# A change to a kernel

A Trainium2 kernel in raw Bass. Each change is traced through the code before it is run; then its result is given, and at the end why.

## The inputs

From the reference program:

~~~python
kernel_name = 'mk_dlrm_tower_d1_rec_r8_5e5980'
~~~

The reference program's inputs, by name, type and shape:

~~~text
r_dense_features: float32 [2048, 128]
ids: int32 [2048, 26]
tbl_0: float32 [1000, 128]
tbl_1: float32 [1250, 128]
tbl_2: float32 [12500, 128]
tbl_3: float32 [125000, 128]
tbl_4: float32 [1000, 128]
tbl_5: float32 [1000, 128]
tbl_6: float32 [12500, 128]
tbl_7: float32 [1250, 128]
tbl_8: float32 [1000, 128]
tbl_9: float32 [12500, 128]
tbl_10: float32 [12500, 128]
tbl_11: float32 [12500, 128]
tbl_12: float32 [1250, 128]
tbl_13: float32 [1000, 128]
tbl_14: float32 [12500, 128]
tbl_15: float32 [1250, 128]
tbl_16: float32 [12500, 128]
tbl_17: float32 [1000, 128]
tbl_18: float32 [12500, 128]
tbl_19: float32 [1250, 128]
tbl_20: float32 [1250, 128]
tbl_21: float32 [1250, 128]
tbl_22: float32 [1250, 128]
tbl_23: float32 [1000, 128]
tbl_24: float32 [1250, 128]
tbl_25: float32 [1000, 128]
W_top1: float32 [607, 512]
b_top1: float32 [512]
W_top2: float32 [512, 256]
b_top2: float32 [256]
W_top3: float32 [256, 1]
~~~

## The kernel

This version passes the check below.

~~~python
from contextlib import ExitStack
import concourse.bass as bass
from concourse import mybir
P = 128
ALU = mybir.AluOpType
ACT = mybir.ActivationFunctionType
F32 = mybir.dt.float32
I32 = mybir.dt.int32
F16 = mybir.dt.float16
U32 = mybir.dt.uint32
F32R = mybir.dt.float32r
SPREAD = (5, 6, 9, 24, 26)
def dlrm_tower(nc, dense, ids, tables, w1, w1_laid, b1, w2, b2, w3, out):
    B, D = dense.shape
    F = len(tables)
    N = F + 1
    H1, H2 = w1.shape[1], w2.shape[1]
    M1, M2 = H1 // P, H2 // P
    L2 = M1 * M2
    PAIRS = N * (N - 1) // 2
    R = 2 * P
    ROUNDS = B // R
    assert D == P and B % (2 * R) == 0 and w1.shape[0] == 2 * D + PAIRS
    PASSES = ROUNDS // 2
    Q = 4
    QS = P // Q
    J = N - 1
    JG = -(-J // Q)
    jcount = [min(JG, J - g * JG) for g in range(Q)]
    HALF = QS // 2
    ACT_Q = 3
    NA, ND = ACT_Q * Q + 1, (Q - ACT_Q) * Q
    rest = [f for f in range(N) if f not in SPREAD]
    groups = []
    for f in rest:
        g = groups[-1] if groups else None
        if g and len(g) < 4 and (len(g) == 1 or f - g[-1] == g[1] - g[0]):
            g.append(f)
        else:
            groups.append([f])
    NG = len(groups)
    X = len(SPREAD)
    V = tables[SPREAD[0] - 1].shape[0]
    KT = 8
    KP = V // KT
    assert V == KP * KT and KP <= P and all(tables[f - 1].shape[0] == V for f in SPREAD)
    KH = KT // 2
    PLACES = 6
    EARLY = 3
    assert X <= PLACES
    at_place = {k: k for k in range(X)}
    with ExitStack() as ctx:
        def sb(name, shape, dt=F32):
            return ctx.enter_context(nc.sbuf_tensor(name, shape, dt))
        def ps(name, shape):
            return ctx.enter_context(nc.psum_tensor(name, shape, F32))
        def sem(name):
            return ctx.enter_context(nc.semaphore(name))
        ident = sb("ident", [P, P])
        ones = sb("ones", [P, P])
        idx = [sb(f"idx{v}", [P, F], I32) for v in range(4)]
        rows = [sb(f"rows{u}", [P, len(rest), D]) for u in range(2)]
        vecs = [sb(f"vecs{s}", [P, 2, P, N]) for s in range(2)]
        inter = sb("inter", [P, JG + 1, P])
        x_hi = sb("x_hi", [P, JG + 1, R], F32R)
        x_lo = sb("x_lo", [P, JG + 1, R], F32R)
        w_hi = sb("w_hi", [P, JG + 1, H1], F32R)
        w_lo = sb("w_lo", [P, JG + 1, H1], F32R)
        w2_sb = sb("w2_sb", [P, M1, H2])
        w3_sb = sb("w3_sb", [P, M2])
        b1_sb = sb("b1_sb", [P, M1])
        b2_sb = sb("b2_sb", [P, M2])
        h1_sb = sb("h1_sb", [P, M1, R])
        h2_sb = sb("h2_sb", [P, M2, R])
        y_sb = sb("y_sb", [P, B // P])
        y_rows = sb("y_rows", [B // P, P])
        ids_all = h1_sb[:, 0:2, :].rearrange("p m r -> p (m r)")[:, 0:B // P * F].bitcast(I32).rearrange(
            "p (t f) -> p t f", f=F)
        w_dense2 = sb("w_dense2", [P, H1])
        ids_f = w_dense2[:, 0:B // P * X].rearrange("p (t k) -> p t k", k=X)
        ids_t = sb("ids_t", [X, B], F16)
        pick_f = inter[0:X, 0:X, :]
        pick = sb("pick", [X, X, P], F16)
        row_of_i = sb("row_of_i", [P, KT], I32)
        row_of = sb("row_of", [P, KT])
        stage = [sb(f"stage{s}", [P, KT * D]) for s in range(2)]
        WP = KT * D // H1
        N_PIECES = X + (JG + 1) // WP
        assert KT * D % H1 == 0 and (JG + 1) % WP == 0
        t_hi = sb("t_hi", [P, X, KT, D], F32R)
        t_lo = sb("t_lo", [P, X, KT, D], F32R)
        def piece(n, hi):
            if n < X:
                return (t_hi if hi else t_lo)[0:KP, n].rearrange("p t d -> p (t d)")
            a = (n - X) * WP
            return (w_hi if hi else w_lo)[:, a:a + WP, :].rearrange("p j n -> p (j n)")
        def staged_piece(n):
            return stage[n % 2][0:KP] if n < X else stage[n % 2][:]
        onehot = [sb(f"onehot{h}", [P, KH, R], F32R) for h in range(2)]
        vec_ps = [ps(f"vec_ps{k}", [P, 512]) for k in range(2)]
        dots_ps = ps("dots_ps", [P, 2, 512])
        h1_ps = ps("h1_ps", [P, M1 // 2, R])
        h2_ps = ps("h2_ps", [P, M2, R])
        ids_ps = ps("ids_ps", [P, 512])
        fetch_ps = ps("fetch_ps", [P, 512])
        ones_set = sem("ones_set")
        ident_made = sem("ident_made")
        picks_zero = sem("picks_zero")
        picks_made = sem("picks_made")
        picks_cast = sem("picks_cast")
        rows_counted = sem("rows_counted")
        rows_cast = sem("rows_cast")
        ids_in = sem("ids_in")
        ids_cast = sem("ids_cast")
        ids_turned = sem("ids_turned")
        ids_ready = sem("ids_ready")
        staged = [sem(f"staged{s}") for s in range(2)]
        hi_made = sem("hi_made")
        lo_made = sem("lo_made")
        pads_zero = sem("pads_zero")
        dense_w_in = sem("dense_w_in")
        mlp_w_in = sem("mlp_w_in")
        dense_w_sum = sem("dense_w_sum")
        x_hi_made = sem("x_hi_made")
        x_lo_made = sem("x_lo_made")
        idx_in = [sem(f"idx_in{v}") for v in range(4)]
        dense_in = [sem(f"dense_in{u}") for u in range(2)]
        gathered = [[sem(f"gathered{u}_{k}") for k in range(NG)] for u in range(2)]
        tiles_begun = sem("tiles_begun")
        transposed = sem("transposed")
        vecs_by_act = sem("vecs_by_act")
        vecs_by_dve = sem("vecs_by_dve")
        ids_spread = sem("ids_spread")
        compared = sem("compared")
        onehot_used = sem("onehot_used")
        fetched = sem("fetched")
        dots_done = sem("dots_done")
        inter_by_act = sem("inter_by_act")
        inter_by_dve = sem("inter_by_dve")
        h1_done = sem("h1_done")
        relu1_done = sem("relu1_done")
        h2_done = sem("h2_done")
        relu2_done = sem("relu2_done")
        y_done = sem("y_done")
        y_kept = sem("y_kept")
        y_turned = sem("y_turned")
        y_ready = sem("y_ready")
        out_written = sem("out_written")
        def groups_of(tiles):
            return (tiles + 2) * NG
        def items(i, r):
            if isinstance(i, int) and 2 * i + r + 1 == ROUNDS:
                return {}
            return {place: (k, i * (2 * X) + (r + 1) * X + k) for place, k in at_place.items()}
        def passes(eng, step):
            step((0, 0), None)
            with eng.Fori(0, PASSES - 1) as i:
                step((i, 1), (i, 0))
                step((i + 1, 0), (i, 1))
            step((PASSES - 1, 1), (PASSES - 1, 0))
            step(None, (PASSES - 1, 1))
        block = ctx.enter_context(nc.Block())
        @block.sync
        def _(sp):
            def load_idx(i, v):
                sp.dma_start(idx[v][:], ids[bass.ds(i * (4 * P) + v * P, P), :]).then_inc(idx_in[v], 16)
            def load_dense(i, v):
                u = v % 2
                sp.dma_start(rows[u][:, 0, :], dense[bass.ds(i * (4 * P) + v * P, P), :]).then_inc(dense_in[u], 16)
            load_idx(0, 0)
            sp.dma_start(ids_all, ids.rearrange("(t p) f -> p t f", p=P)).then_inc(ids_in, 16)
            for v in range(1, 4):
                load_idx(0, v)
            for v in range(2):
                load_dense(0, v)
            for n in range(N_PIECES):
                if n == X:
                    sp.wait_ge(ids_turned, 4)
                    sp.dma_start(w_dense2[:], w1[D + PAIRS:2 * D + PAIRS, :]).then_inc(dense_w_in, 16)
                if n >= 2:
                    sp.wait_ge(hi_made, n - 1)
                    sp.wait_ge(lo_made, n - 1)
                if n < X:
                    src = tables[SPREAD[n] - 1].rearrange("(p t) d -> p (t d)", t=KT)
                else:
                    src = w1_laid[:, (n - X) * WP * H1:(n - X + 1) * WP * H1]
                sp.dma_start(staged_piece(n), src).then_inc(staged[n % 2], 16)
                if n == 1:
                    with nc.allow_non_contiguous_dma(reason="a few hundred numbers, once"):
                        sp.dma_start(b1_sb[:], b1.rearrange("(m p) -> p m", p=P)).then_inc(mlp_w_in, 16)
                        sp.dma_start(b2_sb[:], b2.rearrange("(m p) -> p m", p=P)).then_inc(mlp_w_in, 16)
                        sp.dma_start(w3_sb[:], w3.rearrange("(m p) o -> p (m o)", p=P)).then_inc(mlp_w_in, 16)
                    sp.dma_start(w2_sb[:], w2.rearrange("(m p) n -> p m n", p=P)).then_inc(mlp_w_in, 16)
            def refill(i, v, more):
                sp.wait_ge(transposed, i * (4 * NG) + groups_of(v + 1))
                load_dense(*((i, v + 2) if v < 2 else (i + 1, v - 2)))
                if more:
                    load_idx(i + 1, v)
            with sp.Fori(0, PASSES - 1) as i:
                for v in range(4):
                    refill(i, v, True)
            for v in range(2):
                refill(PASSES - 1, v, False)
            sp.wait_ge(y_ready, 1)
            sp.dma_start(out.rearrange("(t p) o -> t (p o)", p=P), y_rows[:]).then_inc(out_written, 16)
            sp.wait_ge(out_written, 16)
        @block.gpsimd
        def _(pool):
            def gather_tile(v):
                for k, group in enumerate(groups):
                    for f in group:
                        if f:
                            nc.gpsimd.indirect_dma_start(
                                out=rows[v % 2][:, rest.index(f), :], out_offset=None, in_=tables[f - 1][:, :],
                                in_offset=bass.IndirectOffsetOnAxis(ap=idx[v][:, f - 1:f].bitcast(U32), axis=0),
                            ).then_inc(gathered[v % 2][k], 16)
            pool.iota(row_of_i[:], pattern=[[1, KT]], base=0, channel_multiplier=KT).then_inc(rows_counted, 1)
            pool.memset(ones[:], 1.0).then_inc(ones_set, 1)
            pool.memset(pick_f, 0.0).then_inc(picks_zero, 1)
            pool.wait_ge(ones_set, 1)
            pool.affine_select(out=ident[:], in_=ones[:], compare_op=ALU.is_equal, fill=0.0, base=0,
                               pattern=[[-1, P]], channel_multiplier=1).then_inc(ident_made, 1)
            pool.wait_ge(picks_zero, 1)
            pool.affine_select(out=pick_f, in_=pick_f, compare_op=ALU.not_equal, fill=1.0, base=0,
                               pattern=[[-1, X], [0, P]], channel_multiplier=1).then_inc(picks_made, 1)
            with pool.Fori(0, PASSES) as i:
                for v in range(4):
                    pool.wait_ge(idx_in[v], i * 16 + 16)
                    pool.wait_ge(transposed, i * (4 * NG) + groups_of(v - 1))
                    pool.sem_inc(tiles_begun, 1)
                    gather_tile(v)
        @block.tensor
        def _(pe):
            def transpose_rows(i, v, layer2_of=None):
                u = v % 2
                for k, group in enumerate(groups):
                    kk = v * NG + k
                    n_gathers = len([f for f in group if f])
                    pe.wait_ge(gathered[u][k], i * (32 * n_gathers) + (v // 2 + 1) * 16 * n_gathers)
                    if k == 0:
                        pe.wait_ge(dense_in[u], i * 32 + (v // 2 + 1) * 16)
                    freed = vecs_by_dve if kk % 2 else vecs_by_act
                    pe.wait_ge(freed, i * (2 * NG) + kk // 2 + 1)
                    for s, f in enumerate(group):
                        last = pe.transpose(vec_ps[kk % 2][:, s * P:(s + 1) * P], rows[u][:, rest.index(f), :],
                                            ident[:])
                    last.then_inc(transposed, 1)
                    if layer2_of:
                        layer2(*layer2_of, range(k * L2 // NG, (k + 1) * L2 // NG))
            def dots(i, v):
                end = (v + 1) * NG
                vs = vecs[v // 2][:, v % 2]
                pe.wait_ge(vecs_by_act, i * (2 * NG) + (end + 1) // 2 + 1)
                pe.wait_ge(vecs_by_dve, i * (2 * NG) + end // 2 + 1)
                if v % 2 == 0:
                    pe.wait_ge(fetched, i * (2 * X) + (v // 2 + 1) * X)
                for b in range(P):
                    q, n = b // QS, b % QS
                    o = (n % HALF) * J
                    last = pe.matmul(dots_ps[q * 32:q * 32 + N, n // HALF, o:o + J], vs[:, b, :],
                                     vs[:, b, 1:N], start=True, stop=True)
                last.then_inc(dots_done, 1)
            def spread_ids(round_, k):
                pe.matmul(ids_ps[:, 0:R], pick[:, k, :], ids_t[:, bass.ds(round_ * R, R)],
                          start=True, stop=True).then_inc(ids_spread, 1)
            def fetch(k, m, for_round):
                pe.wait_ge(compared, m * 2 + 2)
                if not (isinstance(m, int) and m == 0):
                    pe.wait_ge(fetched, m)
                for h in range(2):
                    for t in range(KH):
                        for part in (t_hi, t_lo):
                            last = pe.matmul(fetch_ps[:, 0:R], part[0:KP, k, h * KH + t, :], onehot[h][0:KP, t, :],
                                             start=(h == 0 and t == 0 and part is t_hi),
                                             stop=(h == 1 and t == KH - 1 and part is t_lo))
                    last.then_inc(onehot_used, 1)
                    if h == 0 and k < X - 1:
                        spread_ids(for_round, k + 1)
            def place(i, v, n):
                work = items(i, v // 2)
                if (v % 2) * 3 + n in work:
                    k, m = work[(v % 2) * 3 + n]
                    fetch(k, m, i * 2 + v // 2 + 1)
            def layer1(i, r, half):
                if half == 0:
                    pe.wait_ge(lo_made, N_PIECES)
                    pe.wait_ge(x_lo_made, i * 4 + (r + 1) * 2)
                    pe.wait_ge(y_kept, i * 2 + r + 1)
                else:
                    pe.wait_ge(relu1_done, i * (2 * M1) + r * M1 + M1 // 2)
                for m in range(M1 // 2):
                    c0 = (half * (M1 // 2) + m) * P
                    for jj in range(JG + 1):
                        w_h, w_l = w_hi[:, jj, c0:c0 + P], w_lo[:, jj, c0:c0 + P]
                        pe.matmul(h1_ps[:, m, :], w_h, x_hi[:, jj, :], start=(jj == 0), stop=False)
                        pe.matmul(h1_ps[:, m, :], w_h, x_lo[:, jj, :], start=False, stop=False)
                        last = pe.matmul(h1_ps[:, m, :], w_l, x_hi[:, jj, :], start=False, stop=(jj == JG))
                last.then_inc(h1_done, 1)
            def layer2(i, r, some):
                for n in some:
                    m, k = n // M1, n % M1
                    if n == 0:
                        pe.wait_ge(relu1_done, i * (2 * M1) + (r + 1) * M1)
                    last = pe.matmul(h2_ps[:, m, :], w2_sb[:, k, m * P:(m + 1) * P],
                                     h1_sb[:, k, :], start=(k == 0), stop=(k == M1 - 1))
                    if n == L2 - 1:
                        last.then_inc(h2_done, 1)
            def layer3(i, r):
                pe.wait_ge(relu2_done, i * (2 * M2) + (r + 1) * M2)
                for t in range(2):
                    for k in range(M2):
                        last = pe.matmul(h1_ps[:, 0, t:t + 1], h2_sb[:, k, t * P:(t + 1) * P], w3_sb[:, k:k + 1],
                                         start=(k == 0), stop=(k == M2 - 1))
                last.then_inc(y_done, 1)
            pe.wait_ge(ident_made, 1)
            pe.wait_ge(ids_cast, X)
            for n, bank in enumerate((vec_ps[0], vec_ps[1], ids_ps, fetch_ps)):
                for t in range(4):
                    last = pe.transpose(bank[0:X, t * P:(t + 1) * P], ids_f[:, 4 * n + t, :], ident[:])
                last.then_inc(ids_turned, 1)
            pe.wait_ge(ids_ready, 4)
            pe.wait_ge(picks_cast, 1)
            pe.sem_inc(transposed, groups_of(0))
            def fetch_first(items_):
                for k in items_:
                    pe.wait_ge(hi_made, k + 1)
                    pe.wait_ge(lo_made, k + 1)
                    fetch(k, k, 0)
            def step(now, prev):
                if now:
                    i, v = now[0], now[1] * 2
                if now and not prev:
                    spread_ids(0, 0)
                    fetch_first(range(EARLY))
                    transpose_rows(i, v)
                    fetch_first(range(EARLY, X))
                    spread_ids(1, 0)
                elif now:
                    if items(*now):
                        spread_ids(i * 2 + now[1] + 1, 0)
                    transpose_rows(i, v)
                if prev:
                    layer1(*prev, 0)
                if now:
                    place(i, v, 0)
                if prev:
                    layer1(*prev, 1)
                if now:
                    dots(i, v)
                    place(i, v, 1)
                    transpose_rows(i, v + 1, prev)
                    place(i, v, 2)
                else:
                    layer2(*prev, range(L2))
                if prev:
                    layer3(*prev)
                if now:
                    place(i, v + 1, 0)
                    dots(i, v + 1)
                    place(i, v + 1, 1)
                    place(i, v + 1, 2)
            pe.wait_ge(mlp_w_in, 64)
            passes(pe, step)
            pe.wait_ge(y_kept, ROUNDS + 1)
            pe.transpose(h2_ps[0:B // P, 0, 0:P], y_sb[:], ident[:]).then_inc(y_turned, 1)
        def copy_vecs(eng, copy, i, v, k, done):
            kk = v * NG + k
            group = groups[k]
            n = len(group)
            step = group[1] - group[0] if n > 1 else 1
            eng.wait_ge(transposed, i * (4 * NG) + groups_of(0) + kk + 1)
            copy(vecs[v // 2][:, v % 2, :, group[0]:group[-1] + 1:step].rearrange("p b f -> p f b"),
                 vec_ps[kk % 2][:, 0:n * P].rearrange("p (f b) -> p f b", f=n)).then_inc(done, 1)
        def copy_inter(copy, q, g, done):
            n = jcount[g]
            src = dots_ps[q * 32:q * 32 + N, :, 0:HALF * J].rearrange(
                "p h (s j) -> p j h s", j=J)[:, g * JG:g * JG + n]
            dst = inter[g * 32:g * 32 + N, 0:n, q * QS:(q + 1) * QS].rearrange("p j (h s) -> p j h s", h=2)
            copy(dst, src).then_inc(done, 1)
        @block.scalar
        def _(act):
            def copy_fetched(slot, k, m):
                act.wait_ge(onehot_used, m * 2 + 2)
                nc.scalar.copy(vecs[slot][:, :, :, SPREAD[k]],
                               fetch_ps[:, 0:R].rearrange("p (t b) -> p t b", t=2)).then_inc(fetched, 1)
            def place(i, v, n):
                work = items(i, v // 2)
                if (v % 2) * 3 + n in work:
                    k, m = work[(v % 2) * 3 + n]
                    copy_fetched((v // 2 + 1) % 2, k, m)
            act.sem_inc(vecs_by_act, 1)
            def split(n):
                act.wait_ge(staged[n % 2], 16 * (n // 2 + 1))
                if n == N_PIECES - 1:
                    act.wait_ge(dense_w_sum, 1)
                nc.scalar.copy(piece(n, True), staged_piece(n)).then_inc(hi_made, 1)
            for n in range(X + 2):
                if n < X:
                    split(n)
                if 2 <= n < EARLY + 2:
                    copy_fetched(0, n - 2, n - 2)
            def take_vectors(i, v):
                for k in range(NG):
                    if (v * NG + k) % 2 == 0:
                        copy_vecs(act, nc.scalar.copy, i, v, k, vecs_by_act)
            def take_products(i, v):
                act.wait_ge(dots_done, i * 4 + v + 1)
                if not (isinstance(i, int) and i == 0 and v == 0):
                    act.wait_ge(x_lo_made, i * 4 + v)
                for q in range(ACT_Q):
                    if q == 2:
                        place(i, v, 1)
                    for g in range(Q):
                        copy_inter(nc.scalar.copy, q, g, inter_by_act)
                nc.scalar.copy(inter[:, JG, :], vecs[v // 2][:, v % 2, :, 0]).then_inc(inter_by_act, 1)
                act.wait_ge(inter_by_act, i * (4 * NA) + (v + 1) * NA)
                act.wait_ge(inter_by_dve, i * (4 * ND) + (v + 1) * ND)
                nc.scalar.copy(x_hi[:, :, (v % 2) * P:(v % 2 + 1) * P], inter[:]).then_inc(x_hi_made, 1)
            def rectify(i, r, what):
                if what < 2:
                    act.wait_ge(h1_done, i * 4 + r * 2 + what + 1)
                    for m in range(M1 // 2):
                        k = what * (M1 // 2) + m
                        nc.scalar.activation(h1_sb[:, k, :], h1_ps[:, m, :], ACT.Relu,
                                             bias=b1_sb[:, k:k + 1]).then_inc(relu1_done, 1)
                else:
                    act.wait_ge(h2_done, i * 2 + r + 1)
                    for m in range(M2):
                        nc.scalar.activation(h2_sb[:, m, :], h2_ps[:, m, :], ACT.Relu,
                                             bias=b2_sb[:, m:m + 1]).then_inc(relu2_done, 1)
            def step(now, prev):
                if now:
                    i, v = now[0], now[1] * 2
                    take_vectors(i, v)
                    if not prev:
                        for k in range(EARLY, X):
                            copy_fetched(0, k, k)
                if prev:
                    rectify(*prev, 0)
                if now:
                    place(i, v, 0)
                if prev:
                    rectify(*prev, 1)
                if now:
                    take_products(i, v)
                    take_vectors(i, v + 1)
                if prev:
                    rectify(*prev, 2)
                if now:
                    place(i, v, 2)
                    place(i, v + 1, 0)
                    if not prev:
                        for n in range(X, N_PIECES):
                            split(n)
                    take_products(i, v + 1)
                    place(i, v + 1, 2)
            act.wait_ge(mlp_w_in, 64)
            act.wait_ge(pads_zero, 1)
            passes(act, step)
        @block.vector
        def _(dve):
            def compare(m):
                dve.wait_ge(ids_spread, m + 1)
                for h in range(2):
                    if not (isinstance(m, int) and m == 0):
                        dve.wait_ge(onehot_used, m * 2 - 1 + h)
                    dve.tensor_tensor(
                        onehot[h][0:KP], ids_ps[0:KP, 0:R].rearrange("p (o r) -> p o r", o=1).to_broadcast([KP, KH, R]),
                        row_of[0:KP, h * KH:(h + 1) * KH].rearrange("p (t o) -> p t o", o=1).to_broadcast([KP, KH, R]),
                        ALU.is_equal).then_inc(compared, 1)
            def place(i, v, n):
                work = items(i, v // 2)
                if (v % 2) * 3 + n in work:
                    k, m = work[(v % 2) * 3 + n]
                    if k < X - 1:
                        compare(m + 1)
            dve.sem_inc(vecs_by_dve, 1)
            dve.sem_inc(y_kept, 1)
            dve.wait_ge(ids_in, 16)
            for k, f in enumerate(SPREAD):
                dve.tensor_copy(ids_f[:, :, k], ids_all[:, :, f - 1]).then_inc(ids_cast, 1)
            dve.wait_ge(rows_counted, 1)
            dve.tensor_copy(row_of[:], row_of_i[:]).then_inc(rows_cast, 1)
            dve.wait_ge(picks_made, 1)
            dve.tensor_copy(pick[:], pick_f).then_inc(picks_cast, 1)
            for n, bank in enumerate((vec_ps[0], vec_ps[1], ids_ps, fetch_ps)):
                dve.wait_ge(ids_turned, n + 1)
                dve.tensor_copy(ids_t[:, n * 512:(n + 1) * 512], bank[0:X, :]).then_inc(ids_ready, 1)
            dve.wait_ge(rows_cast, 1)
            dve.wait_ge(picks_cast, 1)
            dve.memset(inter[:], 0.0).then_inc(pads_zero, 1)
            def split(n):
                dve.wait_ge(hi_made, n + 1)
                dve.tensor_tensor(piece(n, False), staged_piece(n), piece(n, True).bitcast(F32),
                                  ALU.subtract).then_inc(lo_made, 1)
            for k in range(X):
                split(k)
                if k < EARLY:
                    compare(k)
            def split_weights():
                for n in range(X, N_PIECES):
                    if n == N_PIECES - 1:
                        dve.wait_ge(dense_w_in, 16)
                        dve.wait_ge(staged[n % 2], 16 * (n // 2 + 1))
                        dense_part = stage[n % 2][:, (WP - 1) * H1:WP * H1]
                        dve.tensor_tensor(dense_part, dense_part, w_dense2[:], ALU.add).then_inc(dense_w_sum, 1)
                    split(n)
            def take_vectors(i, v):
                for k in range(NG):
                    if (v * NG + k) % 2 == 1:
                        copy_vecs(dve, dve.tensor_copy, i, v, k, vecs_by_dve)
            def take_products(i, v):
                dve.wait_ge(dots_done, i * 4 + v + 1)
                for q in range(ACT_Q, Q):
                    for g in range(Q):
                        copy_inter(dve.tensor_copy, q, g, inter_by_dve)
                place(i, v, 1)
                dve.wait_ge(x_hi_made, i * 4 + v + 1)
                mine = slice((v % 2) * P, (v % 2 + 1) * P)
                dve.tensor_tensor(x_lo[:, :, mine], inter[:], x_hi[:, :, mine].bitcast(F32),
                                  ALU.subtract).then_inc(x_lo_made, 1)
            def step(now, prev):
                if now:
                    i, v = now[0], now[1] * 2
                    if prev and items(*now):
                        compare(items(*now)[0][1])
                    take_vectors(i, v)
                    if not prev:
                        for m in range(EARLY, X + 1):
                            compare(m)
                    place(i, v, 0)
                    take_products(i, v)
                    take_vectors(i, v + 1)
                    place(i, v, 2)
                if prev:
                    dve.wait_ge(y_done, prev[0] * 2 + prev[1] + 1)
                    dve.tensor_copy(y_sb[:, bass.ds(prev[0] * 4 + prev[1] * 2, 2)],
                                    h1_ps[:, 0, 0:2]).then_inc(y_kept, 1)
                if now:
                    place(i, v + 1, 0)
                    if not prev:
                        split_weights()
                    take_products(i, v + 1)
                    place(i, v + 1, 2)
            passes(dve, step)
            dve.wait_ge(y_turned, 1)
            dve.tensor_copy(y_rows[:], h2_ps[0:B // P, 0, 0:P]).then_inc(y_ready, 1)
TABLES = [f"tbl_{f}" for f in range(26)]
INPUTS = ["r_dense_features", "ids", *TABLES, "W_top1", "b_top1", "W_top2", "b_top2", "W_top3"]
def lay_out_w1(w1):
    import numpy as np
    n, d, quadrants = 27, 128, 4
    places = -(-(n - 1) // quadrants)
    laid = np.zeros((128, places + 1, w1.shape[1]), w1.dtype)
    for i in range(n - 1):
        for j in range(i + 1, n):
            g, jj = divmod(j - 1, places)
            laid[32 * g + i, jj] = w1[d + i * n - i * (i + 1) // 2 + j - i - 1]
    laid[:, places] = w1[:d]
    return laid.reshape(128, -1)
def kernel(**inputs):
    import numpy as np
    import concourse.bacc as bacc
    from concourse.bass_utils import run_bass_kernel_spmd
    nc = bacc.Bacc("TRN2", target_bir_lowering=False, num_devices=1)
    given = {name: np.ascontiguousarray(inputs[name]) for name in INPUTS}
    given["W_top1_laid"] = lay_out_w1(given["W_top1"])
    arrays, aps = {}, {}
    for name, a in given.items():
        arrays[f"in_{name}"] = a
        aps[name] = nc.dram_tensor(f"in_{name}", a.shape, mybir.dt.from_np(a.dtype), kind="ExternalInput").ap()
    batch = aps["r_dense_features"].shape[0]
    out = nc.dram_tensor("out", (batch, 1), F32, kind="ExternalOutput").ap()
    dlrm_tower(nc, aps["r_dense_features"], aps["ids"], [aps[t] for t in TABLES], aps["W_top1"],
               aps["W_top1_laid"], aps["b_top1"], aps["W_top2"], aps["b_top2"], aps["W_top3"], out)
    r = run_bass_kernel_spmd(nc, [arrays], core_ids=[0])
    return r.results[0]["out"]
~~~

## The check

Each version is built for the chip and then run in the instruction-level simulator with its race detector on. The run must end, and the outputs must be finite and agree with the reference within bounds. A version can fail by a data race, a semaphore race, a deadlock, NaN or inf, wrong values, a read of memory that it has not written, or a refusal by the build. The simulator fills memory that was never written with NaN and refuses most reads of bytes that still belong to an earlier tile.

## Change 1, to the kernel above

~~~diff
--- before.py
+++ after.py
@@ -413,6 +413,7 @@
                     for g in range(Q):
                         copy_inter(nc.scalar.copy, q, g, inter_by_act)
                 nc.scalar.copy(inter[:, JG, :], vecs[v // 2][:, v % 2, :, 0]).then_inc(inter_by_act, 1)
+            def split_input(i, v):
                 act.wait_ge(inter_by_act, i * (4 * NA) + (v + 1) * NA)
                 act.wait_ge(inter_by_dve, i * (4 * ND) + (v + 1) * ND)
                 nc.scalar.copy(x_hi[:, :, (v % 2) * P:(v % 2 + 1) * P], inter[:]).then_inc(x_hi_made, 1)
@@ -444,6 +445,7 @@
                 if now:
                     take_products(i, v)
                     take_vectors(i, v + 1)
+                    split_input(i, v)
                 if prev:
                     rectify(*prev, 2)
                 if now:
@@ -453,6 +455,7 @@
                         for n in range(X, N_PIECES):
                             split(n)
                     take_products(i, v + 1)
+                    split_input(i, v + 1)
                     place(i, v + 1, 2)
             act.wait_ge(mlp_w_in, 64)
             act.wait_ge(pads_zero, 1)
@@ -511,10 +514,13 @@
                         copy_vecs(dve, dve.tensor_copy, i, v, k, vecs_by_dve)
             def take_products(i, v):
                 dve.wait_ge(dots_done, i * 4 + v + 1)
+                if not (isinstance(i, int) and i == 0 and v == 0):
+                    dve.wait_ge(x_lo_made, i * 4 + v)
                 for q in range(ACT_Q, Q):
                     for g in range(Q):
                         copy_inter(dve.tensor_copy, q, g, inter_by_dve)
                 place(i, v, 1)
+            def split_input(i, v):
                 dve.wait_ge(x_hi_made, i * 4 + v + 1)
                 mine = slice((v % 2) * P, (v % 2 + 1) * P)
                 dve.tensor_tensor(x_lo[:, :, mine], inter[:], x_hi[:, :, mine].bitcast(F32),
@@ -532,6 +538,7 @@
                     take_products(i, v)
                     take_vectors(i, v + 1)
                     place(i, v, 2)
+                    split_input(i, v)
                 if prev:
                     dve.wait_ge(y_done, prev[0] * 2 + prev[1] + 1)
                     dve.tensor_copy(y_sb[:, bass.ds(prev[0] * 4 + prev[1] * 2, 2)],
@@ -541,6 +548,7 @@
                     if not prev:
                         split_weights()
                     take_products(i, v + 1)
+                    split_input(i, v + 1)
                     place(i, v + 1, 2)
             passes(dve, step)
             dve.wait_ge(y_turned, 1)
~~~

### Trace

1. The diff, in order.
- ACT: the two `inter_by_*` waits and the `x_hi` copy leave `take_products` and become `split_input`.
- ACT `step`: `split_input(i, v)` now follows `take_vectors(i, v + 1)`. `split_input(i, v + 1)` directly follows its `take_products`.
- DVE `take_products`: a new wait, `x_lo_made >= i*4 + v`, except at the integer (0, 0).
- DVE: the `x_hi_made` wait and the `x_lo` subtract become `split_input`.
- DVE `step`: `split_input(i, v)` now follows `take_vectors(i, v + 1)` and `place(i, v, 2)`. `split_input(i, v + 1)` precedes `place(i, v + 1, 2)` as before.
- Touched: `inter`, `x_hi`, `x_lo`, `dots_ps` by way of removed ordering, and five semaphores. No shape or allocation changes.

2. Counts. NG: `rest` has 22 entries, giving [0-3],[4,7],[8,10],[11-14],[15-18],[19-22],[23,25], so NG = 7. NA = 13, ND = 4. Every increment still occurs once per tile, so the totals hold.

3. Can the new DVE wait starve? At (0, 1) it needs 1, which DVE's own `split_input(0, 0)` supplied earlier in its queue. In the loop at i = 0, `step((i, 1), ...)` has v = 2 and needs 2, with tiles 0 and 1 already split. `step((i + 1, 0), ...)` needs 4 after tiles 0 to 3. The last pass, v = 3, needs (PASSES-1)*4 + 3, again one per preceding tile. It always asks for an earlier increment of the same queue.

4. Is there a cycle through ACT's later `x_hi`? ACT now runs `take_vectors(i, v + 1)` first, which waits on `transposed`. PE's `transpose_rows(i, v + 1, prev)` follows `dots(i, v)` and `place(i, v, 1)`. It needs gathers, freed `vec_ps` banks and `relu1_done`, the last from `rectify(*prev, 1)`, already passed on ACT. PE's `place(i, v, 1)` needs `compared` from DVE's place 0 and `fetched` from ACT's place 0. None needs `x_hi_made` or `x_lo_made`.

5. DVE runs `place(i, v, 2)` before the split. Its `compare(m + 1)` waits for `ids_spread` and `onehot_used` from PE's `place(i, v, 2)`. That fetch needs `compared` from DVE's place 1 and `fetched` from ACT's place 1 (at `q == 2`), both earlier. ACT's split needs only its own copies' increments and DVE's `copy_inter` increments, also earlier. DVE's later `y_done` wait depends on ACT's `rectify(*prev, 2)`, after ACT's split, which does not wait on that DVE line. In the first step `split_weights` follows on both engines. No cycle appears.

6. `inter` overwrite. ACT's `take_products(i, v + 1)` still waits `x_lo_made >= i*4 + v + 1`, reached only after both splits read tile v. DVE waits for the same count. `x_lo` reads DVE's own copies after `x_hi_made`, behind `inter_by_dve`. Nothing else writes `inter` between.

7. `x_hi` and `x_lo` overwrite while `layer1(*prev, 1)` reads. ACT passed `dots_done`, and PE issued those dots after `layer1`. The Trainium skill states that matmuls start and complete in program order. Splitting later only widens the gap. `layer1` still waits on `x_lo_made`, which follows `x_hi`.

8. `dots_ps`: previously ACT waited for `inter_by_act` and `inter_by_dve` before `take_vectors(i, v + 1)`, so `vecs_by_act` told PE that the bank had been drained. Those waits no longer stand before it, though the `vecs_by_act` and `vecs_by_dve` increments that `dots` waits for still follow each engine's own copies: can `dots(i, v + 1)` write while tile v is still being copied out? PE has other waits before it. `layer3(*prev)` waits for `relu2_done` from `rectify(*prev, 2)`, which ACT issues after `split_input(i, v)` and both its waits. That covers every step with `prev`, the last included, where `items` is empty.

9. The first step has no `prev`. There PE runs `place(0, 1, 0)`, k = 3, before `dots(0, 1)`; `fetch` waits `fetched >= m` with m = 8. The eighth copy is k = 2, made by ACT's `place(0, 0, 2)`, placed after `split_input(0, 0)`. So both counts, 13 and 4, are reached before those dots. The suspicion closes. For even v, the preceding tile's split precedes `take_vectors` as before.

10. `vecs`: the `inter[:, JG, :]` copy reads column 0 of tile v. The early vectors write the other `v % 2` half, and fetched columns go to the other slot. No overlap. Semaphores: each touched one keeps a single incrementing engine, and `inter_by_dve` cannot run ahead past `x_hi_made`.

11. Weighing: no fault found. The riskiest access is `dots(0, 1)` rewriting `dots_ps`, closed by `pe.wait_ge(fetched, m)` in `place(0, 1, 0)`. The forecast is a pass.

Verdict before the run: it passes the check (chance of passing: 90 in 100).

### Result

The version passed the check.

## Why change 1 passed

A near version failed with a data race:

~~~text
RaceCondition: Single-core race (core 0)
WRITE(inter) without proper synchronization with prior op READ(inter) which is DVE instruction #79, but this WRITE is only synchronized with DVE instructions through #78.
Prior Instruction I-3523 : DVE TensorTensor wait:S[x_hi_made]>=R[DVE_tmp_3477] out=[dt.float32r@x_lo_set:[[2048, 128], [256, 8], [1, 128]]] in=[dt.float32@inter_set:[[1024, 128], [1, 1024]], dt.float32@x_hi_set:[[2048, 128], [256, 8], [1, 128]]] op=AluOpType.subtract  update:S[x_lo_made]++1
[cut]
~~~

From that version to this one:

~~~diff
--- before.py
+++ after.py
@@ -515,4 +515,6 @@
             def take_products(i, v):
                 dve.wait_ge(dots_done, i * 4 + v + 1)
+                if not (isinstance(i, int) and i == 0 and v == 0):
+                    dve.wait_ge(x_lo_made, i * 4 + v)
                 for q in range(ACT_Q, Q):
                     for g in range(Q):
~~~

The weakest place is DVE rewriting `inter` for tile v + 1 after its own subtract has read tile v.

In the kernel before the change, `take_products(i, v)` ended with that subtract, and `take_vectors(i, v + 1)` came later on DVE. Its `vecs_by_dve` increments fed the wait in PE's `dots`, and DVE then waited on `dots_done`. So the next `copy_inter` was ordered after the subtract.

The change puts `split_input(i, v)` after `take_vectors(i, v + 1)`, and that chain now starts before the subtract.

What holds it is the added `dve.wait_ge(x_lo_made, i * 4 + v)`. For tile v + 1 it demands the subtract's own increment.

The near version lacks only this wait. Its message names the prior reader: DVE TensorTensor #79, waiting on `x_hi_made`, reading `inter_set` and incrementing `x_lo_made`. The writer is cut off; likely it is DVE's `copy_inter`, since ACT already waited on `x_lo_made`. "Through #78" fits the `compare` in `place(i, v, 2)` just before the split, which PE awaits through `compared` before those dots (likely).

The rule follows from the message and the repair together, with the writer taken as DVE's: a DVE write needs a synchronised path after an earlier DVE read, and queue order did not suffice.

On a chip. No chip run of this version is shown, and a pass in the simulator leaves that open.

The trace in hindsight. Step 6 decided it: "DVE waits for the same count" is the line whose absence failed. It did not show that the old `vecs_by_dve` to `dots_done` chain had been lost, and step 11 named `dots_ps` as the riskiest access instead of `inter`.

Step 1 is false in "five semaphores": the added and moved lines name four, `inter_by_act`, `inter_by_dve`, `x_hi_made` and `x_lo_made`.

The recount confirms NG = 7, NA = 13, ND = 4, and m = 8 for k = 3 in `place(0, 1, 0)`. The pass agrees with steps 3 to 5, which found no deadlock, and with steps 8 and 9 on `dots_ps`. No step rested on left-out lines.

To carry over. When an instruction moves past others on its own engine, check whether a later instruction's semaphore chain was what ordered its reads before that engine's next writes to the same buffer, and whether a direct wait replaces it.
